# A change to a kernel

A Trainium2 kernel in raw Bass for eight cores. Each change is traced through the code before it is run; then its result is given, and at the end why.

## The inputs

From the reference program:

~~~python
kernel_name = 'mk_seq_preln_d1_jaxref_2048_e87a02'
def setup_inputs(seed: int = 0):
    np.random.seed(seed)
    _w = jnp.asarray
    def _L0_attn_setup():
        import jax, jax.numpy as jnp
        import numpy as np
        H, DH, DR = (16, 128, 64)
        DN = DH - DR
        EPS = 1e-06
        def rmsnorm(x, w):
            return x * jax.lax.rsqrt(jnp.mean(x * x, axis=-1, keepdims=True) + EPS) * w
        def apply_rope(x, f):
            B, S, Hh, dr = x.shape
            xp = x.reshape(B, S, Hh, dr // 2, 2)
            x0, x1 = (xp[..., 0], xp[..., 1])
            cos, sin = (f[..., 0], f[..., 1])
            r0 = x0 * cos - x1 * sin
            r1 = x0 * sin + x1 * cos
            return jnp.stack([r0, r1], axis=-1).reshape(B, S, Hh, dr)
        key = jax.random.key(seed)
        ks = jax.random.split(key, 6)
        B, S, D, DL = (2, 2048, 2048, 512)
        x = jax.random.normal(ks[0], (B, S, D), jnp.float32)
        pos = jnp.arange(S, dtype=jnp.float32)[:, None]
        inv = 1.0 / 10000.0 ** (jnp.arange(0, DR, 2, dtype=jnp.float32) / DR)
        theta = pos * inv
        freqs = jnp.stack([jnp.cos(theta), jnp.sin(theta)], axis=-1)
        sc = lambda k, sh: jax.random.normal(k, sh, jnp.float32) * 0.02
        wq_w = sc(ks[1], (H * DH, D))
        wq_b = jnp.zeros((H * DH,), jnp.float32)
        wkv_a_w = sc(ks[2], (DL, D))
        wkv_b_w = sc(ks[3], (2 * H * DH, DL))
        norm_w = jnp.ones((DL,), jnp.float32)
        out_w = sc(ks[4], (D, H * DH))
        out_b = jnp.zeros((D,), jnp.float32)
        return dict(x=x, freqs=freqs, wq_w=wq_w, wq_b=wq_b, wkv_a_w=wkv_a_w, wkv_b_w=wkv_b_w, norm_w=norm_w, out_w=out_w, out_b=out_b)
    _L0_attn_in = _L0_attn_setup()
    def _L0_ffn_setup():
        import jax, jax.numpy as jnp
        import numpy as np
        B, S, H, I = (1, 64, 2048, 6144)
        def _quantized_matmul(x, w, scale):
            wq = w.astype(jnp.float8_e4m3fn).astype(x.dtype)
            y = jnp.einsum('bsi,io->bso', x, wq)
            return y * scale
        key = jax.random.key(seed)
        ks = jax.random.split(key, 7)
        return {'x': jax.random.normal(ks[0], (B, S, H), dtype=jnp.float32), 'gate_w': jax.random.normal(ks[1], (H, I), dtype=jnp.float32) * 0.02, 'up_w': jax.random.normal(ks[2], (H, I), dtype=jnp.float32) * 0.02, 'down_w': jax.random.normal(ks[3], (I, H), dtype=jnp.float32) * 0.02, 'gate_scale': jax.random.uniform(ks[4], (I,), dtype=jnp.float32, minval=0.5, maxval=1.5), 'up_scale': jax.random.uniform(ks[5], (I,), dtype=jnp.float32, minval=0.5, maxval=1.5), 'down_scale': jax.random.uniform(ks[6], (H,), dtype=jnp.float32, minval=0.5, maxval=1.5)}
    _L0_ffn_in = _L0_ffn_setup()
    _d = {
        "L0_attn_x": _L0_attn_in["x"],
        "L0_attn_freqs": _L0_attn_in["freqs"],
        "L0_attn_wq_w": _L0_attn_in["wq_w"],
        "L0_attn_wq_b": _L0_attn_in["wq_b"],
        "L0_attn_wkv_a_w": _L0_attn_in["wkv_a_w"],
        "L0_attn_wkv_b_w": _L0_attn_in["wkv_b_w"],
        "L0_attn_norm_w": _L0_attn_in["norm_w"],
        "L0_attn_out_w": _L0_attn_in["out_w"],
        "L0_attn_out_b": _L0_attn_in["out_b"],
        "L0_ffn_gate_w": _L0_ffn_in["gate_w"],
        "L0_ffn_up_w": _L0_ffn_in["up_w"],
        "L0_ffn_down_w": _L0_ffn_in["down_w"],
        "L0_ffn_gate_scale": _L0_ffn_in["gate_scale"],
        "L0_ffn_up_scale": _L0_ffn_in["up_scale"],
        "L0_ffn_down_scale": _L0_ffn_in["down_scale"],
    }
    _x0 = _d["L0_attn_x"]
    _d["L0_attn_x"] = jax.random.normal(jax.random.fold_in(jax.random.key(seed), 1), (4, 2048, 2048), dtype=_x0.dtype)
    del _x0
    return _d
~~~

## The kernel

This version passes the check below. Parts that the changes do not touch are left out, as marked.

~~~python
import numpy as np
import ml_dtypes
import contextlib
import concourse.bass as bass
import concourse.mybir as mybir
from concourse.bass_utils import run_bass_kernel_spmd
from concourse.alu_op_type import AluOpType as Op
F32 = mybir.dt.float32
BF16 = mybir.dt.bfloat16
FP8 = mybir.dt.float8e4
I32 = mybir.dt.int32
AFT = mybir.ActivationFunctionType
AX = mybir.AxisListType
bfd = ml_dtypes.bfloat16
SS = 1.0 / float(np.sqrt(128.0))
SQRT_MAGIC = 0x1FBD1DF5
VW = 130
def head_plan(h):
    jobs = []
    if h < 15:
        n = h + 1
        v = [(("V", h // 4 + 1, 4 * (h % 4) + i), 4) for i in range(4)] if h < 12 else []
        jobs = [(("K", n, 0), 4), (("Q", n, 0), 16), (("K", n, 1), 4), (("K", n, 2), 4), (("Q", n, 1), 16),
                (("K", n, 3), 4), (("N", n), 3)]
        jobs += v[0:1] + [(("X", n), 1)] + v[1:2] + [(("Y", n), 1)] + v[2:]
    steps = [[] for _ in range(12)]
    ends = [[] for _ in range(12)]
    total = sum(u for _, u in jobs)
    done = 0
    s = 0
    for job, u in jobs:
        at = 0
        while at < u:
            quota = -(-(s + 1) * total // 12)
            take = min(u - at, quota - done)
            if take <= 0:
                s += 1
                continue
            steps[s].append((job, at, take))
            at += take
            done += take
        ends[s].append(job)
    if h > 0:
        steps[1].insert(0, (("O", h - 1, 1), 0, 4))
        ends[1].insert(0, ("O", h - 1, 1))
    steps[5].insert(0, (("O", h, 0), 0, 4))
    ends[5].insert(0, ("O", h, 0))
    return steps, ends
def first_plan():
    jobs = [("Q", 0, 0), ("Q", 0, 1), ("K", 0, 0), ("K", 0, 1), ("V", 0, 0), ("K", 0, 2), ("K", 0, 3), ("V", 0, 1),
            ("N", 0), ("V", 0, 2), ("V", 0, 3), ("X", 0), ("V", 0, 4), ("V", 0, 5), ("Y", 0)]
    return jobs + [("V", 0, tt) for tt in range(6, 16)]
UNITS = {"Q": 16, "K": 4, "V": 4, "N": 3, "X": 1, "Y": 1, "O": 4}
KIND_COUNT = {
    "T": lambda n, half: 2 * n + half + 1,
    "Q": lambda h, qb: 2 * h + qb + 1,
    "K": lambda h, tb: 4 * h + tb + 1,
    "V": lambda g, tt: 16 * g + tt + 1,
    "N": lambda h: h + 1,
    "X": lambda h: h + 1,
    "Y": lambda h: h + 1,
    "O": lambda h, qb: 2 * h + qb + 1,
}
def count(job):
    return KIND_COUNT[job[0]](*job[1:])
def build_nc():
    nc = bass.Bass("TRN2", target_bir_lowering=False)
    def din(name, shape, dt=F32):
        return nc.dram_tensor(name, shape, dt, kind="ExternalInput")
    xq_d = din("xq", [1024, 2048])
    xo_d = din("xo", [1024, 2048])
    wkva_d = din("wkva", [4, 128, 2048])
# ... lines 73 to 76 left out
    gu_d = din("gu", [48, 128, 4096])
    dn_d = din("dn", [4, 128, 48 * 512])
# ... lines 79 to 84 left out
    out_d = nc.dram_tensor("out", [1024, 2048], F32, kind="ExternalOutput")
    res_d = nc.dram_tensor("res_scr", [1024, 2048], F32, kind="Internal")
    es = contextlib.ExitStack()
    sem = lambda n: es.enter_context(nc.semaphore(n))
    A = bass.AP
    place = [16512]
    def at(name, cols, dt, offset):
        return nc.alloc_sbuf_tensor_at(name, [128, cols], dt, offset=offset)
    def take(nbytes):
        place[0] += nbytes
        return place[0] - nbytes
# ... lines 96 to 114 left out
    XQT = at("XQT", 16384, BF16, o_xqt)
    OT = at("OT", 16384, BF16, o_ot)
    LATT = at("LATT", 8192, BF16, o_latt)
    VB = [at("VBa", 8320, BF16, o_vb0), at("VBb", 8320, BF16, o_vb1)]
    KB = [at("KBa", 2048, BF16, o_kb), at("KBb", 2048, BF16, o_kb + 4096)]
    QB = [at("QBa", 1024, BF16, o_qb), at("QBb", 1024, BF16, o_qb + 2048)]
    WQ = [at(f"WQ{i}", 2048, BF16, o_wq + 4096 * i) for i in range(3)]
    WK = [at(f"WK{i}", 512, BF16, o_wk + 1024 * i) for i in range(2)]
    WV = [at(f"WV{i}", 2048, BF16, o_wv + 4096 * i) for i in range(2)]
    KSQ = at("KSQ", 2048, BF16, o_ksq)
    QSQ = at("QSQ", 1024, BF16, o_qsq)
    ON = [at("ONa", 512, BF16, o_on), at("ONb", 512, BF16, o_on + 1024)]
    P = [at(f"P{i}", 1024, BF16, o_p + 2048 * i) for i in range(4)]
    X = [at(f"X{i}", 2048, F32, o_ot + 8192 * i) for i in range(4)]
    XOT = [at("XOTa", 8192, BF16, o_vb0), at("XOTb", 8192, BF16, o_vb1)]
    WKVA = [at(f"WKVA{i}", 2048, BF16, o_wolo + 4096 * i) for i in range(4)]
    LATU = at("LATU", 2048, F32, o_wolo + 16384)
    LSQ = at("LSQ", 2048, BF16, o_wolo + 24576)
    RS = at("RS", 512, F32, o_wolo + 28672)
    XH = [at(f"XH{i}", 2048, BF16, o_ksq + 4096 * i) for i in range(4)]
    WO = ([at(f"WO{i}", 2048, BF16, o_wolo + 4096 * i) for i in range(8)]
          + [at(f"WO{8 + i}", 2048, BF16, o_vb0 + 4096 * i) for i in range(4)]
          + [at(f"WO{12 + i}", 2048, BF16, o_latt + 4096 * i) for i in range(4)])
    RES = [at("RES0", 2048, F32, o_wq), at("RES1", 2048, F32, o_wq + 8192), at("RES2", 2048, F32, o_kb),
# ... lines 139 to 141 left out
    W8 = [at(f"W8{i}", 4096, FP8, o_vb1 + 4096 * i) for i in range(4)]
    FUSE = at("FUSE", 49152, BF16, o_ot)
    SIL = [at(f"SIL{i}", 512, BF16, o_qb + 1024 * i) for i in range(3)]
    WD = [at("WDa", 24576, FP8, o_kb), at("WDb", 24576, FP8, o_xqt)]
    RB = [at(f"RB{i}", 512, F32, o_ksq + 2048 * i) for i in range(4)]
    OB = [at(f"OB{i}", 512, F32, o_ksq + 8192 + 2048 * i) for i in range(3)]
    OUTB = at("OUTB", 2048, F32, o_bc)
    DSC = at("DSC", 2048, F32, o_bc)
    CF = at("CF", 256, F32, o_cf)
    CB = at("CB", 512, BF16, o_cb)
    IDF, WQB, NORMW, GSC, USC = CF[:, 0:128], CF[:, 128:144], CF[:, 144:148], CF[:, 148:196], CF[:, 196:244]
    IDB, ONES, MASK = CB[:, 0:128], CB[:, 128:256], A(CB, 256, [[512, 128], [128, 2], [1, 128]])
    so = [o_small]
    def small(name, cols, dt=F32):
        so[0] += 32 * (-(-cols * 4 // 32))
        return at(name, cols, dt, so[0] - 32 * (-(-cols * 4 // 32)))
# ... lines 158 to 160 left out
    WROPE = small("WROPE", 16)
    WQBG = small("WQBG", 16)
    EPSC = small("EPSC", 2)
    BNS = [small("BNSa", 24), small("BNSb", 24)]
    MV = [small(f"MV{i}", 2) for i in range(4)]
    SD = [small("SDa", 1), small("SDb", 1)]
    RSTD = small("RSTD", 8)
    NM = small("NM", 2)
    M2 = small("M2", 1)
    DG = small("DG", 2)
    ONEF = small("ONEF", 128)
    NBS = small("NBS", 2)
    XX = small("XX", 1)
    Y0 = small("Y0", 1)
    YR = small("YR", 1)
    YT = small("YT", 1)
    NEGB = small("NEGB", 2)
    RL = small("RL", 4)
    PS = es.enter_context(nc.psum_tensor("PS", [128, 4096], F32))
    def bank(i, lo=0, hi=512):
        return PS[:, i * 512 + lo:i * 512 + hi]
    def bankb(i):
        return PS[:, i * 512:(i + 1) * 512].bitcast(BF16)
# ... lines 184 to 192 left out
    d_wo = [sem(f"d_wo{i}") for i in range(4)]
    d_r = [sem(f"d_r{i}") for i in range(4)]
    d_spill = [sem(f"d_spill{i}") for i in range(4)]
    d_gu = [sem(f"d_gu{i}") for i in range(4)]
    d_dn = [sem(f"d_dn{i}") for i in range(2)]
# ... lines 198 to 202 left out
    v_var = sem("v_var")
    v_xh = sem("v_xh")
    v_latt = sem("v_latt")
    v_q = sem("v_q")
    v_ksq = sem("v_ksq")
    v_qsq = sem("v_qsq")
    v_n = sem("v_n")
    v_x = sem("v_x")
    v_y = sem("v_y")
    v_v = sem("v_v")
# ... lines 213 to 215 left out
    v_add = sem("v_add")
# ... lines 217 to 219 left out
    s_t = sem("s_t")
# ... lines 221 to 223 left out
    s_k = sem("s_k")
    s_o = sem("s_o")
    s_exp = sem("s_exp")
    s_silu = sem("s_silu")
    g_res = sem("g_res")
    t_rope = sem("t_rope")
    t_t = sem("t_t")
    t_lat = sem("t_lat")
    t_ss = sem("t_ss")
    t_q = sem("t_q")
    t_k = sem("t_k")
    t_n = sem("t_n")
    t_x = sem("t_x")
    t_y = sem("t_y")
    t_v = sem("t_v")
    t_o = sem("t_o")
    t_s = sem("t_s")
    t_av = sem("t_av")
    t_p = sem("t_p")
    t_g = sem("t_g")
    t_u = sem("t_u")
    t_d = sem("t_d")
    ENDED = {"T": t_t, "Q": t_q, "K": t_k, "N": t_n, "X": t_x, "Y": t_y, "V": t_v, "O": t_o}
    EVICTED = {"T": s_t, "Q": v_q, "K": s_k, "N": v_n, "X": v_x, "Y": v_y, "V": v_v, "O": s_o}
    PLAN = [head_plan(h) for h in range(16)]
    order = [("T", n, half) for n in range(16) for half in range(2)] + first_plan()
    for h in range(16):
        for st in PLAN[h][0]:
            order += [job for job, lo, _ in st if lo == 0]
    order += [("O", 15, 1)]
    order += [("T", 16 + t, half) for t in range(8) for half in range(2)]
    RING = {job: i for i, job in enumerate(order)}
    def ring(job):
        return 6 + RING[job] % 2
    def ring_prev(job):
        return order[RING[job] - 2] if RING[job] >= 2 else None
    def step(gs):
        h, s = divmod(gs, 12)
        qb, j = (0, s) if s < 4 else (1, s - 4)
        off = max(0, j - 4 * qb) * 128
        return h, s, qb, j, off
    def masked(s):
        return s < 4 or s >= 8
    def mask_count(gs):
        h, s = divmod(gs, 12)
        return 8 * h + (s + 1 if s < 4 else s - 3)
    def p_ap(gs, lo, n):
        return A(P[gs % 4], lo, [[1024, 128], [512, 2], [1, n]])
    def ffn_order():
        return [(2 * g + k, qb) for g in range(24) for qb in range(2) for k in range(2)]
    FFN = ffn_order()
    FIDX = {x: i for i, x in enumerate(FFN)}
    def sync_prog(e):
        e.dma_start(out=CB[:, :], in_=cb_d.ap()[:, :]).then_inc(d_idb, 16)
        for n in range(4):
            e.dma_start(out=X[n][:, :], in_=xq_d.ap()[n * 128:(n + 1) * 128, :]).then_inc(d_x[n], 16)
        e.dma_start(out=CF[:, :], in_=cf_d.ap()[:, :]).then_inc(d_const, 16)
        e.dma_start(out=C2s[0:64, :], in_=c2_d.ap()[:, :]).then_inc(d_const, 16)
        e.dma_start(out=M2s[0:64, :], in_=m2_d.ap()[:, :]).then_inc(d_const, 16)
        for n in range(4, 16):
            src = xq_d if n < 8 else xo_d
            e.wait_ge(v_xh, n - 3)
            e.dma_start(out=X[n % 4][:, :], in_=src.ap()[(n % 8) * 128:(n % 8 + 1) * 128, :]).then_inc(d_x[n % 4], 16)
        e.dma_start(out=OUTB[:, :], in_=A(outb_d, 0, [[0, 128], [1, 2048]])).then_inc(d_outb, 16)
        for t in range(8):
            if t < 2:
                e.wait_ge(t_q, count(("Q", 15, 1)))
                e.wait_ge(t_k, count(("K", 15, 3)))
            elif t < 4:
                e.wait_ge(t_av, 192)
                e.wait_ge(t_o, 32)
            else:
                e.wait_ge(d_spill[t % 4], 16 * (t // 4))
                e.wait_ge(v_xh, 16 + t - 3)
            e.dma_start(out=RES[t % 4][:, :], in_=xq_d.ap()[t * 128:(t + 1) * 128, :]).then_inc(d_r[t % 4], 16)
            if t >= 2:
                e.wait_ge(v_add, 4 * (t - 1))
                e.dma_start(out=res_d.ap()[(t - 2) * 128:(t - 1) * 128, :],
                            in_=RES[(t - 2) % 4][:, :]).then_inc(d_spill[(t - 2) % 4], 16)
        for t in range(6, 8):
            e.wait_ge(v_add, 4 * (t + 1))
            e.dma_start(out=res_d.ap()[t * 128:(t + 1) * 128, :],
                        in_=RES[t % 4][:, :]).then_inc(d_spill[t % 4], 16)
        for i in range(4):
            e.wait_ge(d_spill[i], 32)
        e.wait_ge(v_xh, 24)
        e.dma_start(out=DSC[:, :], in_=A(dsc_d, 0, [[0, 128], [1, 2048]])).then_inc(d_dsc, 16)
        for m in range(32):
# ... lines 312 to 314 left out
            else:
                e.wait_ge(t_t, 48)
            e.dma_start(out=RB[m % 4][:, :],
                        in_=res_d.ap()[t * 128:(t + 1) * 128, db * 512:(db + 1) * 512]).then_inc(d_rb[m % 4], 16)
            if m >= 3:
                q = m - 3
# ... lines 321 to 326 left out
                        in_=OB[q % 3][:, :]).then_inc(d_ob[q % 3], 16)
        for i in range(3):
            e.wait_ge(d_ob[i], 16 * len(range(i, 32, 3)))
    def gpsimd_prog(e):
        for dl in range(4):
            e.dma_start(out=WKVA[dl][:, :], in_=wkva_d.ap()[dl, :, :]).then_inc(d_wkva[dl], 16)
        def load_wo(c0, c1):
            for c in range(c0, c1):
                e.dma_start(out=WO[c][:, :], in_=wo_d.ap()[c * 128:(c + 1) * 128, :]).then_inc(d_wo[c // 4], 16)
        for h in range(16):
            if h >= 3:
                e.wait_ge(t_q, count(("Q", h - 3, 1)))
            e.dma_start(out=WQ[h % 3][:, :], in_=wq_d.ap()[h, :, :]).then_inc(d_wq[h % 3], 16)
            if h >= 2:
                e.wait_ge(t_k, count(("K", h - 2, 3)))
            e.dma_start(out=WK[h % 2][:, :], in_=wk_d.ap()[h, :, :]).then_inc(d_wk[h % 2], 16)
            if h in (0, 1, 3, 7):
                g = (0, 1, 3, 7).index(h)
                if g >= 2:
                    e.wait_ge(t_v, count(("V", g - 2, 15)))
                e.dma_start(out=WV[g % 2][:, :], in_=wv_d.ap()[g, :, :]).then_inc(d_wv[g % 2], 16)
            if 4 <= h < 8:
                load_wo(2 * (h - 4), 2 * (h - 4) + 2)
        e.wait_ge(t_av, 144)
        load_wo(8, 12)
        e.wait_ge(t_k, count(("K", 15, 3)))
        load_wo(12, 16)
        for i in range(4):
            e.wait_ge(t_av, 192)
            e.dma_start(out=W8[i][:, :], in_=gu_d.ap()[i, :, :]).then_inc(d_gu[i], 16)
        e.wait_ge(d_outb, 16)
        for t in range(8):
            e.wait_ge(d_r[t % 4], 16 * (t // 4 + 1))
            e.tensor_tensor(RES[t % 4][:, :], RES[t % 4][:, :], OUTB[:, :], Op.add).then_inc(g_res, 1)
        for io in range(4, 48):
            last = FIDX[(io - 4, 1)]
            e.wait_ge(t_u, last + 1)
            e.dma_start(out=W8[io % 4][:, :], in_=gu_d.ap()[io, :, :]).then_inc(d_gu[io % 4], 16)
            if io == 12:
                for i in range(4):
                    e.wait_ge(d_spill[i], 32)
                e.wait_ge(v_xh, 24)
                e.dma_start(out=WD[0][:, :], in_=dn_d.ap()[0, :, :]).then_inc(d_dn[0], 16)
        e.wait_ge(t_u, 96)
        e.dma_start(out=WD[1][:, :], in_=dn_d.ap()[1, :, :]).then_inc(d_dn[1], 16)
        for db in range(2, 4):
            e.wait_ge(t_d, 8 * (db - 1))
            e.dma_start(out=WD[db % 2][:, :], in_=dn_d.ap()[db, :, :]).then_inc(d_dn[db % 2], 16)
        for i in range(2):
            e.wait_ge(d_dn[i], 32)
    def vector_prog(e):
        nch = [0]
        def chain(ins):
            nch[0] += 1
            ins.then_inc(v_chain, 1)
            e.wait_ge(v_chain, nch[0])
        def stats(n):
            e.wait_ge(d_x[n % 4], 16 * (n // 4 + 1))
            for k in range(4):
                ins = e.bn_stats(BNS[n % 2][:, 6 * k:6 * k + 6], X[n % 4][:, k * 512:(k + 1) * 512])
            chain(ins)
            e.bn_aggr(MV[n % 4][:, 0:2], BNS[n % 2][:, 0:24]).then_inc(v_var, 1)
        def normalise(n):
            e.wait_ge(s_sd, n + 1)
            e.wait_ge(v_var, n + 1)
            chain(e.reciprocal(RSTD[:, n % 8:n % 8 + 1], SD[n % 2][:, 0:1]))
            if n >= 4:
                e.wait_ge(t_t, count(("T", n - 4, 1)))
            e.tensor_scalar(XH[n % 4][:, :], X[n % 4][:, :], MV[n % 4][:, 0:1], RSTD[:, n % 8:n % 8 + 1],
                            Op.subtract, Op.mult).then_inc(v_xh, 1)
        def latent(tb):
            e.wait_ge(s_rs, tb + 1)
            chain(e.reciprocal(RS[:, :], RS[:, :]))
            for dl in range(4):
                e.wait_ge(s_lat, 4 * tb + dl + 1)
                e.tensor_mul(LATT[:, dl * 2048 + tb * 512:dl * 2048 + tb * 512 + 512],
                             LATU[:, dl * 512:(dl + 1) * 512], RS[:, :]).then_inc(v_latt, 1)
        def evict(job):
            kind = job[0]
            b = ring(job)
            if kind == "Q":
                _, h, qb = job
                e.wait_ge(t_q, count(job))
                e.tensor_scalar(QB[h % 2][:, qb * 512:(qb + 1) * 512], bank(b), WROPE[:, h:h + 1],
                                WQBG[:, h:h + 1], Op.mult, Op.add).then_inc(v_q, 1)
                if qb == 1:
                    e.wait_ge(v_q, count(job))
                    e.tensor_mul(QSQ[:, :], QB[h % 2][:, :], QB[h % 2][:, :]).then_inc(v_qsq, 1)
            elif kind == "K":
                _, h, tb = job
                if tb == 3:
                    e.wait_ge(s_k, count(job))
                    e.tensor_mul(KSQ[:, :], KB[h % 2][:, :], KB[h % 2][:, :]).then_inc(v_ksq, 1)
            elif kind == "V":
                _, g, tt = job
                e.wait_ge(t_v, count(job))
                e.tensor_copy(A(VB[g % 2], tt * 4 * VW, [[8320, 128], [VW, 4], [1, 128]]),
                              bank(b)).then_inc(v_v, 1)
            elif kind == "N":
                e.wait_ge(t_n, count(job))
                e.tensor_reduce(NM[:, 0:1], bank(b, 0, 16), AX.X, Op.max)
                e.tensor_reduce(NM[:, 1:2], bank(b, 16, 24), AX.X, Op.max).then_inc(v_n, 1)
            elif kind == "X":
                e.wait_ge(t_x, count(job))
                chain(e.tensor_reduce(M2[0:2, 0:1], PS[0:2, b * 512:b * 512 + 128], AX.X, Op.max))
                e.tensor_scalar(DG[0:2, 0:2], IDF[0:2, 0:2], M2[0:2, 0:1], None, Op.mult).then_inc(v_x, 1)
            elif kind == "Y":
                h = job[1]
                e.wait_ge(t_y, count(job))
                chain(e.tensor_copy(NBS[:, 0:2], bank(b, 0, 2)))
                chain(e.tensor_scalar(XX[:, 0:1], NBS[:, 0:1], NBS[:, 1:2], None, Op.mult))
                chain(e.tensor_scalar(Y0[:, 0:1].bitcast(I32), XX[:, 0:1].bitcast(I32), 1, None,
                                      Op.logical_shift_right))
                chain(e.tensor_scalar(Y0[:, 0:1].bitcast(I32), Y0[:, 0:1].bitcast(I32), float(SQRT_MAGIC), None,
                                      Op.add))
                chain(e.reciprocal(YR[:, 0:1], Y0[:, 0:1]))
                chain(e.scalar_tensor_tensor(YT[:, 0:1], XX[:, 0:1], YR[:, 0:1], Y0[:, 0:1], Op.mult, Op.add))
                if h >= 2:
                    e.wait_ge(s_exp, 12 * (h - 1))
                e.tensor_scalar(NEGB[:, h % 2:h % 2 + 1], YT[:, 0:1], -0.5 * SS, None, Op.mult).then_inc(v_y, 1)
        def mask(gs):
            h, s, qb, j, off = step(gs)
            if masked(s):
                e.wait_ge(s_exp, gs + 1)
                e.tensor_mul(p_ap(gs, off, 128), p_ap(gs, off, 128), MASK).then_inc(v_mask, 1)
        def heads_out(gs):
            h, s, qb, j, off = step(gs)
            if j % 2 == 0 or j < 4 * qb:
                return
            bk = (j // 2) % 2
            b = 4 + bk
            e.wait_ge(t_av, gs + 1)
            chain(e.reciprocal(RL[:, 2 * bk:2 * bk + 2], A(PS, b * 512 + 128, [[4096, 128], [256, 2]])))
            if bk == 0 and h > 0:
                e.wait_ge(t_o, count(("O", h - 1, qb)))
            for k in range(2):
                ins = e.tensor_scalar(ON[qb][:, (2 * bk + k) * 128:(2 * bk + k + 1) * 128],
                                      bank(b, 256 * k, 256 * k + 128), RL[:, 2 * bk + k:2 * bk + k + 1], None, Op.mult)
            ins.then_inc(v_on, 1)
        e.memset(EPSC[:, 0:1], 1.0e-5)
        e.memset(EPSC[:, 1:2], 1.0e-6)
# ... lines 468 to 483 left out
        latent(2)
        e.wait_ge(t_lat, 16)
        for g in range(2):
            e.memset(A(VB[g], 128, [[8320, 128], [VW, 64]]), 1.0).then_inc(v_ones, 1)
        e.wait_ge(v_wqb, 1)
        for job in first_plan():
            evict(job)
            if job == ("Q", 0, 1):
                latent(3)
        mask(0)
        for h in range(16):
            for s in range(12):
                gs = h * 12 + s
                for job in PLAN[h][1][s]:
                    if job[0] != "O":
                        evict(job)
                if gs + 1 < 192:
                    mask(gs + 1)
                heads_out(gs)
        for t in range(8):
            r = RES[t % 4]
            e.wait_ge(g_res, t + 1)
            for d in range(4):
                e.wait_ge(t_p, 4 * t + d + 1)
                e.tensor_add(r[:, d * 512:(d + 1) * 512], bank(d), r[:, d * 512:(d + 1) * 512]).then_inc(v_add, 1)
                e.wait_ge(v_add, 4 * t + d + 1)
                ins = e.bn_stats(BNS[t % 2][:, 6 * d:6 * d + 6], r[:, d * 512:(d + 1) * 512])
            chain(ins)
            e.bn_aggr(MV[t % 4][:, 0:2], BNS[t % 2][:, 0:24]).then_inc(v_var, 1)
            e.wait_ge(v_var, 16 + t + 1)
            e.wait_ge(s_sd, 16 + t + 1)
            chain(e.reciprocal(RSTD[:, t % 8:t % 8 + 1], SD[t % 2][:, 0:1]))
            if t >= 2:
                e.wait_ge(t_t, count(("T", 16 + t - 2, 1)))
            e.tensor_scalar(XH2[t % 2][:, :], r[:, :], MV[t % 4][:, 0:1], RSTD[:, t % 8:t % 8 + 1],
                            Op.subtract, Op.mult).then_inc(v_xh, 1)
        for f, (io, qb) in enumerate(FFN):
            e.wait_ge(t_u, f + 1)
            e.wait_ge(s_silu, f + 1)
            e.scalar_tensor_tensor(FUSE[:, io * 1024 + qb * 512:io * 1024 + qb * 512 + 512], bank(2 * (f % 3) + 1),
                                   USC[:, io:io + 1], SIL[f % 3][:, :], Op.mult, Op.mult).then_inc(v_fuse, 1)
        e.wait_ge(d_dsc, 16)
        for m in range(32):
# ... lines 527 to 533 left out
    def scalar_prog(e):
        def sqrt_var(n):
            e.wait_ge(v_var, n + 1)
            if n >= 2:
                e.wait_ge(v_xh, n - 1)
            e.activation(SD[n % 2][:, 0:1], MV[n % 4][:, 1:2], AFT.Sqrt, bias=EPSC[:, 0:1], scale=1.0).then_inc(s_sd, 1)
        def transposed(n):
            for half in range(2):
                job = ("T", n, half)
                e.wait_ge(t_t, count(job))
                if n < 8:
                    out = A(XQT, half * 8 * 1024 + n * 128, [[16384, 128], [1024, 8], [1, 128]])
                elif n < 16:
                    out = A(XOT[n // 4 - 2], half * 8 * 512 + (n % 4) * 128, [[8192, 128], [512, 8], [1, 128]])
                else:
                    out = A(X2T, half * 8 * 1024 + (n - 16) * 128, [[16384, 128], [1024, 8], [1, 128]])
                e.activation(out, bankb(ring(job)), AFT.Identity).then_inc(s_t, 1)
        def lat_out(tb, dl):
            e.wait_ge(t_lat, 4 * tb + dl + 1)
            if tb > 0:
                e.wait_ge(t_ss, tb)
            e.activation(LSQ[:, dl * 512:(dl + 1) * 512], bank(dl), AFT.Square).then_inc(s_lsq, 1)
            if tb > 0:
                e.wait_ge(v_latt, 4 * tb)
            e.activation(LATU[:, dl * 512:(dl + 1) * 512], bank(dl), AFT.Identity,
                         scale=NORMW[:, dl:dl + 1]).then_inc(s_lat, 1)
        def rms(tb):
            e.wait_ge(t_ss, tb + 1)
            if tb > 0:
                e.wait_ge(v_latt, 4 * tb)
            e.activation(RS[:, :], bank(4), AFT.Sqrt, bias=EPSC[:, 1:2], scale=1.0 / 512).then_inc(s_rs, 1)
        def evict(job):
            if job[0] == "K":
                _, h, tb = job
                e.wait_ge(t_k, count(job))
                e.activation(KB[h % 2][:, tb * 512:(tb + 1) * 512], bank(ring(job)), AFT.Identity).then_inc(s_k, 1)
            elif job[0] == "O":
                _, h, qb = job
                e.wait_ge(t_o, count(job))
                e.activation(OT[:, h * 1024 + qb * 512:h * 1024 + qb * 512 + 512], bankb(ring(job))[:, 0:512],
                             AFT.Identity).then_inc(s_o, 1)
        def exps(gs):
            h, s, qb, j, off = step(gs)
            w = 512 - off
            e.wait_ge(t_s, gs + 1)
            if s == 0:
                e.wait_ge(v_y, h + 1)
            if gs >= 4:
                e.wait_ge(t_av, gs - 3)
            e.activation(p_ap(gs, off, w), A(PS, (gs % 2) * 1024 + off, [[4096, 128], [512, 2], [1, w]]), AFT.Exp,
                         bias=NEGB[:, h % 2:h % 2 + 1], scale=SS).then_inc(s_exp, 1)
        e.wait_ge(d_const, 48)
        sqrt_var(0)
# ... lines 587 to 600 left out
        for job in first_plan():
# ... lines 602 to 614 left out
        for f, (io, qb) in enumerate(FFN):
# ... lines 616 to 619 left out
    def tensor_prog(e):
        def ring_free(job):
            before = ring_prev(job)
            if before is not None:
                e.wait_ge(EVICTED[before[0]], count(before))
        def transposes(n, xh):
            e.wait_ge(v_xh, n + 1)
            for half in range(2):
                job = ("T", n, half)
                ring_free(job)
                for k in range(8):
                    c = half * 8 + k
                    mm = e.matmul(bankb(ring(job))[:, k * 128:(k + 1) * 128], xh[:, c * 128:(c + 1) * 128], IDB,
                                  is_transpose=True, start=(k == 0), stop=(k == 7))
                mm.then_inc(t_t, 1)
        def xh_block(c, tb):
            if tb < 2:
                return XQT[:, c * 1024 + tb * 512:c * 1024 + tb * 512 + 512]
            return XOT[tb - 2][:, c * 512:(c + 1) * 512]
        def lat(tb, dl):
            if tb == 0:
                e.wait_ge(d_wkva[dl], 16)
            else:
                e.wait_ge(s_lat, 4 * (tb - 1) + dl + 1)
            if dl == 0:
                e.wait_ge(s_t, 8 * (tb + 1))
            for c in range(16):
                mm = e.matmul(bank(dl), WKVA[dl][:, c * 128:(c + 1) * 128], xh_block(c, tb),
                              start=(c == 0), stop=(c == 15))
            mm.then_inc(t_lat, 1)
        def sumsq(tb):
            e.wait_ge(s_lsq, 4 * tb + 4)
            if tb > 0:
                e.wait_ge(s_rs, tb)
            for dl in range(4):
                mm = e.matmul(bank(4), ONES, LSQ[:, dl * 512:(dl + 1) * 512], start=(dl == 0), stop=(dl == 3))
            mm.then_inc(t_ss, 1)
        def work(job, lo, n):
            kind = job[0]
            b = ring(job)
            last = lo + n == UNITS[kind]
            if lo == 0:
                ring_free(job)
            if kind == "Q":
                _, h, qb = job
                if lo == 0 and qb == 0:
                    e.wait_ge(d_wq[h % 3], 16 * (h // 3 + 1))
                for c in range(lo, lo + n):
                    mm = e.matmul(bank(b), WQ[h % 3][:, c * 128:(c + 1) * 128], xh_block(c, qb),
                                  start=(c == 0), stop=(c == 15))
            elif kind == "K":
                _, h, tb = job
                if lo == 0 and tb == 0:
                    e.wait_ge(d_wk[h % 2], 16 * (h // 2 + 1))
                if lo == 0 and h == 0:
                    e.wait_ge(v_latt, 4 * (tb + 1))
                for dl in range(lo, lo + n):
                    mm = e.matmul(bank(b), WK[h % 2][:, dl * 128:(dl + 1) * 128],
                                  LATT[:, dl * 2048 + tb * 512:dl * 2048 + tb * 512 + 512],
                                  start=(dl == 0), stop=(dl == 3))
            elif kind == "V":
                _, g, tt = job
                if lo == 0 and tt == 0:
                    e.wait_ge(d_wv[g % 2], 16 * (g // 2 + 1))
                if lo == 0 and g == 0:
                    e.wait_ge(v_latt, 4 * (tt // 4 + 1))
                for dl in range(lo, lo + n):
                    mm = e.matmul(bank(b), LATT[:, dl * 2048 + tt * 128:dl * 2048 + (tt + 1) * 128],
                                  WV[g % 2][:, dl * 512:(dl + 1) * 512], start=(dl == 0), stop=(dl == 3))
            elif kind == "N":
                h = job[1]
                if lo == 0:
                    e.wait_ge(v_ksq, h + 1)
                    e.wait_ge(v_qsq, h + 1)
                for k in range(8 * lo, 8 * (lo + n)):
                    sq = KSQ[:, k * 128:(k + 1) * 128] if k < 16 else QSQ[:, (k - 16) * 128:(k - 15) * 128]
                    mm = e.matmul(bank(b, k, k + 1), sq, ONES[:, 0:1], start=(k == 0), stop=(k == 23))
            elif kind == "X":
                e.wait_ge(v_n, job[1] + 1)
                mm = e.matmul(PS[0:2, b * 512:b * 512 + 128], NM[:, 0:2], IDF, start=True, stop=True)
            elif kind == "Y":
                e.wait_ge(v_x, job[1] + 1)
                mm = e.matmul(bank(b, 0, 2), ONEF[0:2, 0:128], DG[0:2, 0:2], start=True, stop=True)
            else:
                _, h, qb = job
                e.wait_ge(v_on, 4 * h + 2 * qb + 2)
                for i in range(4):
                    mm = e.matmul(bankb(b)[:, i * 128:(i + 1) * 128], ON[qb][:, i * 128:(i + 1) * 128], IDB,
                                  is_transpose=True, start=(i == 0), stop=(i == 3))
            if last:
                mm.then_inc(ENDED[kind], 1)
        def scores(gs):
            h, s, qb, j, off = step(gs)
            if s == 0:
                e.wait_ge(s_k, count(("K", h, 3)))
                e.wait_ge(v_q, count(("Q", h, 1)))
            if gs >= 2:
                e.wait_ge(s_exp, gs - 1)
            for o in range(2):
                mm = e.matmul(PS[:, (gs % 2) * 1024 + o * 512 + off:(gs % 2) * 1024 + o * 512 + 512],
                              KB[h % 2][:, o * 1024 + j * 128:o * 1024 + (j + 1) * 128],
                              QB[h % 2][:, qb * 512 + off:qb * 512 + 512], start=True, stop=True)
            mm.then_inc(t_s, 1)
        def values(gs):
            h, s, qb, j, off = step(gs)
            g = h // 4
            if s == 0 and h % 4 == 0:
                e.wait_ge(v_v, count(("V", g, 15)))
                e.wait_ge(v_ones, 2)
            if masked(s):
                e.wait_ge(v_mask, mask_count(gs))
            else:
                e.wait_ge(s_exp, gs + 1)
            i0 = max(0, j - 4 * qb)
            for i in range(i0, 4):
                bk = i // 2
                if j == 0 and i % 2 == 0 and h * 2 + qb > 0:
                    e.wait_ge(v_on, 4 * h + 2 * qb + bk - 1)
                for o in range(2):
                    mm = e.matmul(bank(4 + bk, 256 * (i % 2), 256 * (i % 2) + 129),
                                  P[gs % 4][:, o * 512 + i * 128:o * 512 + (i + 1) * 128],
                                  A(VB[g % 2], ((o * 8 + j) * 4 + h % 4) * VW, [[8320, 128], [1, 129]]),
                                  start=(j == 0 and o == 0 and i % 2 == 0),
                                  stop=(j == 4 * qb + i and o == 1), skip_group_check=True)
            mm.then_inc(t_av, 1)
        e.wait_ge(d_idb, 16)
        for n in range(4):
            transposes(n, XH[n % 4])
        e.wait_ge(v_c2, 1)
        e.matmul(bank(5, 0, 16), M2s[0:64, :], C2Q[0:64, 0:16], start=True, stop=True).then_inc(t_rope, 1)
        for tb in range(4):
            for dl in range(4):
# ... lines 752 to 757 left out
        for job in first_plan():
            work(job, 0, UNITS[job[0]])
            if job == ("Q", 0, 0):
                sumsq(3)
        scores(0)
        for h in range(16):
            for s in range(12):
                gs = h * 12 + s
                if gs + 1 < 192:
                    scores(gs + 1)
                for job, lo, n in PLAN[h][0][s]:
                    work(job, lo, n)
                values(gs)
        work(("O", 15, 1), 0, 4)
        for t in range(8):
            for d in range(4):
                if t == 0 and d == 0:
                    e.wait_ge(s_o, 32)
                    e.wait_ge(s_exp, 192)
                if t > 0:
                    e.wait_ge(v_add, 4 * (t - 1) + d + 1)
                for c in range(16):
                    if t == 0 and d == 0 and c % 4 == 0:
                        e.wait_ge(d_wo[c // 4], 64)
                    mm = e.matmul(bank(d), OT[:, c * 1024 + t * 128:c * 1024 + (t + 1) * 128],
                                  WO[c][:, d * 512:(d + 1) * 512], start=(c == 0), stop=(c == 15))
                mm.then_inc(t_p, 1)
                if t > 0 and d == 1:
                    transposes(16 + t - 1, XH2[(t - 1) % 2])
        for f, (io, qb) in enumerate(FFN):
            if qb == 0:
                e.wait_ge(d_gu[io % 4], 16 * (io // 4 + 1))
            if f == 0:
                e.wait_ge(v_add, 32)
            if f == 2:
                e.wait_ge(s_t, 48)
            if f < 2:
                e.wait_ge(s_t, 40)
            if f >= 3:
                e.wait_ge(s_silu, f - 2)
            for c in range(16):
                mm = e.matmul(bank(2 * (f % 3)), W8[io % 4][:, c * 128:(c + 1) * 128],
                              X2T[:, c * 1024 + qb * 512:c * 1024 + qb * 512 + 512], start=(c == 0), stop=(c == 15))
            mm.then_inc(t_g, 1)
            if f >= 3:
                e.wait_ge(v_fuse, f - 2)
            for c in range(16):
                mm = e.matmul(bank(2 * (f % 3) + 1), W8[io % 4][:, 2048 + c * 128:2048 + (c + 1) * 128],
                              X2T[:, c * 1024 + qb * 512:c * 1024 + qb * 512 + 512], start=(c == 0), stop=(c == 15))
            mm.then_inc(t_u, 1)
            if f == 0:
                transposes(23, XH2[1])
        e.wait_ge(v_fuse, 96)
        for m in range(32):
            db, t = divmod(m, 8)
            if t == 0:
                e.wait_ge(d_dn[db % 2], 16 * (db // 2 + 1))
            if m >= 2:
                e.wait_ge(v_out, m - 1)
            for c in range(48):
                mm = e.matmul(bank(6 + m % 2), FUSE[:, c * 1024 + t * 128:c * 1024 + (t + 1) * 128],
                              WD[db % 2][:, c * 512:(c + 1) * 512], start=(c == 0), stop=(c == 47))
            mm.then_inc(t_d, 1)
    with nc.Block() as blk:
        blk.sync(sync_prog)
        blk.gpsimd(gpsimd_prog)
# ... lines 824 to 828 left out
_NC = [None]
# ... lines 830 to 837 left out
    def strips(w, n, width):
        k = w.shape[1] // 128
        return con(w.reshape(n, width, k, 128).transpose(0, 3, 2, 1)).reshape(n, 128, k * width)
# ... lines 841 to 874 left out
def _m2_np():
    m2 = np.zeros((64, 128), dtype=np.float32)
    for i in range(32):
        for cc in range(2):
            for d in range(2):
                m2[2 * i + cc, 64 + 2 * i + d] = 1.0
    return m2
def _cb_np(h):
    i = np.arange(128)[:, None]
    j = np.arange(128)[None, :]
    cb = np.ones((128, 512), dtype=np.float32)
    cb[:, 0:128] = np.eye(128)
    cb[:, 256:384] = (i <= j)
    cb[:, 384:512] = float(h)
    return np.ascontiguousarray(cb.astype(bfd))
~~~

## The check

Each version is built for the chip and then run in the instruction-level simulator with its race detector on. The run must end, and the outputs must be finite and agree with the reference within bounds. A version can fail by a data race, a semaphore race, a deadlock, NaN or inf, wrong values, a read of memory that it has not written, or a refusal by the build. The simulator fills memory that was never written with NaN and refuses most reads of bytes that still belong to an earlier tile. The race detector takes semaphore waits and drains, with what follows from them, as order. Queue order serves between TensorE's matmuls and transposes, except in the row-tile case below; on another engine it does not order a compute instruction's write after an earlier compute instruction's read, whatever the distance. It also counts as data races, when nothing orders them, two engines on one PSUM bank and 32-partition quadrant, reads included; two matmuls from different row tiles of one tiling mode into one bank and quadrant; and two Pool instructions in which different Q7 cores both read or both write the same 16 partitions, the cores being counted from each operand's start partition. A wait on an engine's compute instruction covers its earlier compute instructions. Most reads of SBUF or PSUM bytes last written under another tensor's name are refused, padding included.

## Change 1, to the kernel above

~~~diff
--- before.py
+++ after.py
@@ -15,42 +15,49 @@
 SS = 1.0 / float(np.sqrt(128.0))
 SQRT_MAGIC = 0x1FBD1DF5
 VW = 130
+A_SPLIT = [5, 5, 6, 5, 5, 6]
 def head_plan(h):
-    jobs = []
+    steps = [[] for _ in range(12)]
+    ends = [[] for _ in range(12)]
+    def put(s, job, lo=0, n=None):
+        n = UNITS[job[0]] if n is None else n
+        steps[s].append((job, lo, n))
+        if lo + n == UNITS[job[0]]:
+            ends[s].append(job)
     if h < 15:
         n = h + 1
-        v = [(("V", h // 4 + 1, 4 * (h % 4) + i), 4) for i in range(4)] if h < 12 else []
-        jobs = [(("K", n, 0), 4), (("Q", n, 0), 16), (("K", n, 1), 4), (("K", n, 2), 4), (("Q", n, 1), 16),
-                (("K", n, 3), 4), (("N", n), 3)]
-        jobs += v[0:1] + [(("X", n), 1)] + v[1:2] + [(("Y", n), 1)] + v[2:]
-    steps = [[] for _ in range(12)]
-    ends = [[] for _ in range(12)]
-    total = sum(u for _, u in jobs)
-    done = 0
-    s = 0
-    for job, u in jobs:
-        at = 0
-        while at < u:
-            quota = -(-(s + 1) * total // 12)
-            take = min(u - at, quota - done)
-            if take <= 0:
-                s += 1
-                continue
-            steps[s].append((job, at, take))
-            at += take
-            done += take
-        ends[s].append(job)
-    if h > 0:
-        steps[1].insert(0, (("O", h - 1, 1), 0, 4))
-        ends[1].insert(0, ("O", h - 1, 1))
-    steps[5].insert(0, (("O", h, 0), 0, 4))
-    ends[5].insert(0, ("O", h, 0))
+        side = {0: [("K", n, 0)], 1: [("K", n, 1)], 2: [("K", n, 2)], 3: [("K", n, 3)], 8: [("N", n)],
+                9: [("X", n)], 10: [("Y", n)]}
+        if h < 12:
+            for i, st in enumerate((5, 7, 9, 11)):
+                side.setdefault(st, []).append(("V", h // 4 + 1, 4 * (h % 4) + i))
+    else:
+        side = {}
+    for s in range(12):
+        if h > 0 and s == 2:
+            put(s, ("O", h - 1, 1))
+        if s == 6:
+            put(s, ("O", h, 0))
+        if h < 15 and s < 6:
+            at = sum(A_SPLIT[3 * (s // 3):s])
+            first = A_SPLIT[s] // 2
+            put(s, ("Q", n, s // 3), at, first)
+            for job in side.get(s, []):
+                put(s, job)
+            put(s, ("Q", n, s // 3), at + first, A_SPLIT[s] - first)
+        else:
+            for job in side.get(s, []):
+                put(s, job)
+    if h == 15:
+        for k in range(28):
+            s = 7 + k // 6
+            put(s, ("P", 0, k // 16), k % 16, 1)
     return steps, ends
 def first_plan():
     jobs = [("Q", 0, 0), ("Q", 0, 1), ("K", 0, 0), ("K", 0, 1), ("V", 0, 0), ("K", 0, 2), ("K", 0, 3), ("V", 0, 1),
             ("N", 0), ("V", 0, 2), ("V", 0, 3), ("X", 0), ("V", 0, 4), ("V", 0, 5), ("Y", 0)]
     return jobs + [("V", 0, tt) for tt in range(6, 16)]
-UNITS = {"Q": 16, "K": 4, "V": 4, "N": 3, "X": 1, "Y": 1, "O": 4}
+UNITS = {"Q": 16, "K": 4, "V": 4, "N": 3, "X": 1, "Y": 1, "O": 4, "P": 16}
 KIND_COUNT = {
     "T": lambda n, half: 2 * n + half + 1,
     "Q": lambda h, qb: 2 * h + qb + 1,
@@ -60,6 +67,7 @@
     "X": lambda h: h + 1,
     "Y": lambda h: h + 1,
     "O": lambda h, qb: 2 * h + qb + 1,
+    "P": lambda t, d: 4 * t + d + 1,
 }
 def count(job):
     return KIND_COUNT[job[0]](*job[1:])
@@ -243,20 +251,28 @@
     t_g = sem("t_g")
     t_u = sem("t_u")
     t_d = sem("t_d")
-    ENDED = {"T": t_t, "Q": t_q, "K": t_k, "N": t_n, "X": t_x, "Y": t_y, "V": t_v, "O": t_o}
-    EVICTED = {"T": s_t, "Q": v_q, "K": s_k, "N": v_n, "X": v_x, "Y": v_y, "V": v_v, "O": s_o}
+    ENDED = {"T": t_t, "Q": t_q, "K": t_k, "N": t_n, "X": t_x, "Y": t_y, "V": t_v, "O": t_o, "P": t_p}
+    EVICTED = {"T": s_t, "Q": v_q, "K": s_k, "N": v_n, "X": v_x, "Y": v_y, "V": v_v, "O": s_o, "P": v_add}
     PLAN = [head_plan(h) for h in range(16)]
-    order = [("T", n, half) for n in range(16) for half in range(2)] + first_plan()
+    order = [(("T", n, half), 6 + half) for n in range(16) for half in range(2)]
+    order += [(job, 5 + i % 3) for i, job in enumerate(first_plan())]
     for h in range(16):
         for st in PLAN[h][0]:
-            order += [job for job, lo, _ in st if lo == 0]
-    order += [("O", 15, 1)]
-    order += [("T", 16 + t, half) for t in range(8) for half in range(2)]
-    RING = {job: i for i, job in enumerate(order)}
+            order += [(job, 6 + job[2] % 2 if job[0] == "P" else 6 if job[0] == "Q" else 7)
+                      for job, lo, _ in st if lo == 0]
+    order += [(("P", 0, 2), 6), (("P", 0, 3), 7), (("O", 15, 1), 6)]
+    order += [(("T", 16 + t, half), 6 + half) for t in range(8) for half in range(2)]
+    BANK = dict(order)
+    assert len(BANK) == len(order)
+    BEFORE = {}
+    latest = {}
+    for job, b in order:
+        BEFORE[job] = latest.get(b)
+        latest[b] = job
     def ring(job):
-        return 6 + RING[job] % 2
+        return BANK[job]
     def ring_prev(job):
-        return order[RING[job] - 2] if RING[job] >= 2 else None
+        return BEFORE[job]
     def step(gs):
         h, s = divmod(gs, 12)
         qb, j = (0, s) if s < 4 else (1, s - 4)
@@ -269,6 +285,8 @@
         return 8 * h + (s + 1 if s < 4 else s - 3)
     def p_ap(gs, lo, n):
         return A(P[gs % 4], lo, [[1024, 128], [512, 2], [1, n]])
+    def out_bank(t, d):
+        return 6 + d % 2 if t == 0 else d
     def ffn_order():
         return [(2 * g + k, qb) for g in range(24) for qb in range(2) for k in range(2)]
     FFN = ffn_order()
@@ -333,6 +351,9 @@
         def load_wo(c0, c1):
             for c in range(c0, c1):
                 e.dma_start(out=WO[c][:, :], in_=wo_d.ap()[c * 128:(c + 1) * 128, :]).then_inc(d_wo[c // 4], 16)
+        def load_wd(db, k):
+            e.dma_start(out=WD[db % 2][:, k * 4096:(k + 1) * 4096],
+                        in_=dn_d.ap()[db, :, k * 4096:(k + 1) * 4096]).then_inc(d_dn[db % 2], 16)
         for h in range(16):
             if h >= 3:
                 e.wait_ge(t_q, count(("Q", h - 3, 1)))
@@ -351,29 +372,33 @@
         load_wo(8, 12)
         e.wait_ge(t_k, count(("K", 15, 3)))
         load_wo(12, 16)
-        for i in range(4):
-            e.wait_ge(t_av, 192)
-            e.dma_start(out=W8[i][:, :], in_=gu_d.ap()[i, :, :]).then_inc(d_gu[i], 16)
         e.wait_ge(d_outb, 16)
         for t in range(8):
+            if t == 2:
+                e.wait_ge(t_av, 192)
+                for i in range(4):
+                    e.dma_start(out=W8[i][:, :], in_=gu_d.ap()[i, :, :]).then_inc(d_gu[i], 16)
             e.wait_ge(d_r[t % 4], 16 * (t // 4 + 1))
             e.tensor_tensor(RES[t % 4][:, :], RES[t % 4][:, :], OUTB[:, :], Op.add).then_inc(g_res, 1)
         for io in range(4, 48):
             last = FIDX[(io - 4, 1)]
             e.wait_ge(t_u, last + 1)
             e.dma_start(out=W8[io % 4][:, :], in_=gu_d.ap()[io, :, :]).then_inc(d_gu[io % 4], 16)
-            if io == 12:
+            if io == 14:
                 for i in range(4):
                     e.wait_ge(d_spill[i], 32)
                 e.wait_ge(v_xh, 24)
-                e.dma_start(out=WD[0][:, :], in_=dn_d.ap()[0, :, :]).then_inc(d_dn[0], 16)
+            if io in range(14, 38, 4):
+                load_wd(0, (io - 14) // 4)
         e.wait_ge(t_u, 96)
-        e.dma_start(out=WD[1][:, :], in_=dn_d.ap()[1, :, :]).then_inc(d_dn[1], 16)
+        for k in range(6):
+            load_wd(1, k)
         for db in range(2, 4):
             e.wait_ge(t_d, 8 * (db - 1))
-            e.dma_start(out=WD[db % 2][:, :], in_=dn_d.ap()[db, :, :]).then_inc(d_dn[db % 2], 16)
+            for k in range(6):
+                load_wd(db, k)
         for i in range(2):
-            e.wait_ge(d_dn[i], 32)
+            e.wait_ge(d_dn[i], 192)
     def vector_prog(e):
         nch = [0]
         def chain(ins):
@@ -490,26 +515,36 @@
             evict(job)
             if job == ("Q", 0, 1):
                 latent(3)
+        def add(t, d):
+            r = RES[t % 4]
+            if d == 0:
+                e.wait_ge(g_res, t + 1)
+            e.wait_ge(t_p, 4 * t + d + 1)
+            e.tensor_add(r[:, d * 512:(d + 1) * 512], bank(out_bank(t, d)), r[:, d * 512:(d + 1) * 512]).then_inc(v_add, 1)
+            e.wait_ge(v_add, 4 * t + d + 1)
+            ins = e.bn_stats(BNS[t % 2][:, 6 * d:6 * d + 6], r[:, d * 512:(d + 1) * 512])
+            if d == 3:
+                chain(ins)
+                e.bn_aggr(MV[t % 4][:, 0:2], BNS[t % 2][:, 0:24]).then_inc(v_var, 1)
         mask(0)
         for h in range(16):
             for s in range(12):
                 gs = h * 12 + s
                 for job in PLAN[h][1][s]:
-                    if job[0] != "O":
+                    if job[0] == "P":
+                        add(job[1], job[2])
+                    elif job[0] != "O":
                         evict(job)
                 if gs + 1 < 192:
                     mask(gs + 1)
-                heads_out(gs)
+                if gs > 0:
+                    heads_out(gs - 1)
+        heads_out(191)
         for t in range(8):
             r = RES[t % 4]
-            e.wait_ge(g_res, t + 1)
             for d in range(4):
-                e.wait_ge(t_p, 4 * t + d + 1)
-                e.tensor_add(r[:, d * 512:(d + 1) * 512], bank(d), r[:, d * 512:(d + 1) * 512]).then_inc(v_add, 1)
-                e.wait_ge(v_add, 4 * t + d + 1)
-                ins = e.bn_stats(BNS[t % 2][:, 6 * d:6 * d + 6], r[:, d * 512:(d + 1) * 512])
-            chain(ins)
-            e.bn_aggr(MV[t % 4][:, 0:2], BNS[t % 2][:, 0:24]).then_inc(v_var, 1)
+                if (t, d) != (0, 0):
+                    add(t, d)
             e.wait_ge(v_var, 16 + t + 1)
             e.wait_ge(s_sd, 16 + t + 1)
             chain(e.reciprocal(RSTD[:, t % 8:t % 8 + 1], SD[t % 2][:, 0:1]))
@@ -700,6 +735,15 @@
             elif kind == "Y":
                 e.wait_ge(v_x, job[1] + 1)
                 mm = e.matmul(bank(b, 0, 2), ONEF[0:2, 0:128], DG[0:2, 0:2], start=True, stop=True)
+            elif kind == "P":
+                _, t, d = job
+                if lo == 0 and d == 0:
+                    e.wait_ge(s_o, 31)
+                for c in range(lo, lo + n):
+                    if d == 0 and c % 4 == 0:
+                        e.wait_ge(d_wo[c // 4], 64)
+                    mm = e.matmul(bank(b), OT[:, c * 1024 + t * 128:c * 1024 + (t + 1) * 128],
+                                  WO[c][:, d * 512:(d + 1) * 512], start=(c == 0), stop=(c == 15))
             else:
                 _, h, qb = job
                 e.wait_ge(v_on, 4 * h + 2 * qb + 2)
@@ -767,22 +811,26 @@
                     scores(gs + 1)
                 for job, lo, n in PLAN[h][0][s]:
                     work(job, lo, n)
-                values(gs)
+                if gs > 0:
+                    values(gs - 1)
+        values(191)
+        work(("P", 0, 1), 12, 4)
+        work(("P", 0, 2), 0, 16)
+        work(("P", 0, 3), 0, 16)
         work(("O", 15, 1), 0, 4)
-        for t in range(8):
+        for t in range(1, 8):
             for d in range(4):
-                if t == 0 and d == 0:
+                if t == 1:
+                    e.wait_ge(s_exp, 192)
+                else:
+                    e.wait_ge(v_add, 4 * (t - 1) + d + 1)
+                if t == 4 and d == 0:
                     e.wait_ge(s_o, 32)
-                    e.wait_ge(s_exp, 192)
-                if t > 0:
-                    e.wait_ge(v_add, 4 * (t - 1) + d + 1)
                 for c in range(16):
-                    if t == 0 and d == 0 and c % 4 == 0:
-                        e.wait_ge(d_wo[c // 4], 64)
                     mm = e.matmul(bank(d), OT[:, c * 1024 + t * 128:c * 1024 + (t + 1) * 128],
                                   WO[c][:, d * 512:(d + 1) * 512], start=(c == 0), stop=(c == 15))
                 mm.then_inc(t_p, 1)
-                if t > 0 and d == 1:
+                if d == 1:
                     transposes(16 + t - 1, XH2[(t - 1) % 2])
         for f, (io, qb) in enumerate(FFN):
             if qb == 0:
@@ -811,7 +859,7 @@
         for m in range(32):
             db, t = divmod(m, 8)
             if t == 0:
-                e.wait_ge(d_dn[db % 2], 16 * (db // 2 + 1))
+                e.wait_ge(d_dn[db % 2], 96 * (db // 2 + 1))
             if m >= 2:
                 e.wait_ge(v_out, m - 1)
             for c in range(48):
~~~

### Trace

1. Hunks in order.
 - `head_plan`: fixed steps; Q split by `A_SPLIT`; head 15 gets 28 "P" units. `UNITS`/`KIND_COUNT` gain P.
 - `ENDED`/`EVICTED` gain `t_p`/`v_add`; `order` carries banks 5, 6, 7; `BEFORE` replaces `RING`; `out_bank` added.
 - gpsimd: `load_wd` in 6 chunks on `d_dn`; W8 loads moved inside the RES loop at t=2; final waits 192.
 - vector: `add(t, d)`; `heads_out` one step later.
 - tensor: "P" work; `values` one step later; t=0 projection in banks 6/7; O(15,1) after P(0,3); `d_dn` waits of 96.

2. Plan arithmetic. For s=0,1,2, `at` is 0, 5, 10 and the sizes are 5, 5, 6, so 16 units; s=3..5 repeat this for Q(n,1). K(n,0..3) run at steps 0..3, N/X/Y at 8/9/10, V at 5/7/9/11. In head 15, s=7 takes k=0..5, s=8 6..11, s=9 12..17, s=10 18..23, s=11 24..27. P(0,0) ends at s=9 and P(0,1) stops at unit 11; `work(("P", 0, 1), 12, 4)` finishes it. Each job has one lo==0 entry, so the assert holds.

3. Do the banks follow tensor order? Step 2 starts O(h-1,1), then K(n,2), both in bank 7; step 3 starts Q(n,1) in 6, then K(n,3) in 7. Q stays open in bank 6 over three steps and no other job enters 6. At the end, bank 6 runs Q(15,1), P(0,0), P(0,2), O(15,1), T(16,0), with waits `v_q` 32, `v_add` 1, `v_add` 3, `s_o` 32. Bank 7 runs O(15,0), P(0,1), P(0,3), T(16,1), with `s_o` 31, `v_add` 2, `v_add` 4. Each matches the previous reader.

4. Bank 5 in `first_plan`: 25 jobs, i%3==0 in bank 5, the last being i=24, V(0,0,15). `values(0)` also starts bank 5, with no `v_on` wait. It has `e.wait_ge(v_v, count(("V", g, 15)))` = 16, and the chain K(0,1), K(0,3), V... is held by `ring_free`. No collision.

5. Q(0,0) is the first ring job in bank 5, so `ring_prev` is None, yet the rope matmul wrote `bank(5, 0, 16)`. Who orders its reader? The reader is in left-out vector lines. Before Q(0,0) the printed code has `transposes` waiting on `v_xh` and `sumsq` waiting on `s_rs`, where `rms(tb)` waits `v_latt` 4*tb, that is after `latent(0)`. A vector reader before those is covered. Its exact place is not printed; this stays a small risk.

6. First-plan liveness: K(0,3) needs `v_latt` 16, made by `latent(3)` after the eviction of Q(0,1). Tensor has done both Qs by then, and `sumsq(3)` follows Q(0,0). K(0,1) needs `v_q` 1, V(0,0) needs `v_q` 2, K(0,2) needs `s_k` 1. No cycle.

7. Lagged `values`: at iteration gs tensor runs scores(gs+1), work, values(gs-1). `exps(gs)` waits `t_av` gs-3, so values(gs-4) is done, the last reader of P[gs%4]. That is met at iteration gs-3. scores(gs+1) needs exp(gs-1), whose own need is values(gs-5). At gs=1, values(0) needs `v_mask` 1 from `mask(0)`. Live.

8. Lagged `heads_out`: at vector iteration 12h, heads_out(12h-1) waits `t_av` 12h, which tensor gives at iteration 12h. values(12h) runs at 12h+1 and waits `v_on` 4h-1 and 4h, both reached. O(h-1,1) at step 2 waits `v_on` 4h; O(h,0) at step 6 waits 4h+2, given at vector iteration 4. Bank overlap: heads_out for j=1 reads bank 4 while values j=2 writes i=2,3 in bank 5. Clean. The end case heads_out(191) follows values(191), which needs mask(191) from iteration 190.

9. Same-step vector/tensor pairs: step 9 is X then V in bank 7; V waits `v_x`, and vector evicts X at iteration 9 before any mask(10). Step 2's K(n,2) waits `s_o`, a scalar eviction; the scalar loop is partly left out, but its inputs (`t_o`, then `t_k`) come without needing later exps.

10. Early K/Q writes. K(n,0) now evicts at head h step 0 into KB[(h+1)%2], last read by scores of head h-1. `t_k` follows those on TensorE, and a wait covers earlier instructions. QB is the same. KSQ (step 3) and QSQ (step 5) follow vector's earlier `t_n` wait. NEGB: `s_exp` 12(n-1)=12h covers head h-1.
 V(2,0) at h=4 step 5 writes VB[0]; its last reader is values(47) at iteration 48, before. Closed.

11. "P" operands: t=0 reads OT columns c*1024..+128. For c=15 that is O(15,0), count 31, waited. O(15,1) writes from column 512 on; t=4 waits `s_o` 32. WO: `d_wo` 64 each (four loads of 16) is awaited in P(0,0). WO8..11 load after `t_av` 144, WO12..15 after K(15,3). The `t_av` 192 wait now sits at t==2, so it blocks none of these loads.

12. Does vector block in `add(0,0)` at iteration 189? It needs `g_res` 1: gpsimd needs `d_outb` and `d_r[0]`; sync loads RES0 after Q(15,1) and K(15,3), both in head 14. `t_p` 1 comes at s=9. Then P(0,2) needs `v_add` 1, P(0,3) `v_add` 2, O(15,1) `v_add` 3 and `v_on` 64. RES2 waits `t_o` 32, needed only by t=2. No cycle.

13. O(15,1) now follows t=0's projection, so `t_p` 4 no longer covers its reading of ON[1]. Could XH2 or RES3 overwrite it? Sync waits `t_o` 32 for RES2/RES3. XH2's address is left out; vector first waits `s_sd` 17 from scalar, whose placement behind the O(15,1) eviction is also left out. The printed sizes leave four P tiles, 8192 bytes, free for two XH2 tiles; P's readers end before `t_p` 2. No printed line gives a conflict.

14. `add` itself: bn_stats d=0..3 use distinct BNS columns, and `chain(ins)` at d=3 covers all. Banks for t=1 are 0..3 after `s_exp` 192; for t>=2, `v_add` 4(t-1)+d+1 is the former reader. FFN banks 4/5 open after `v_add` 32, past the last `heads_out`.

15. WD chunks: io=14,18,22,26,30,34 give k=0..5, 6×4096=24576 bytes; 6×16=96 per load, 192 for two. db=2 is issued after `t_d` 8, db=3 after 16. Each wait is for the full count of what can be in flight. The spill and `v_xh` 24 gates precede k=0. W8 still follows `t_av` 192 over VBb. The cast stays on the Pool queue, as the Trainium skill's DMA page requires.

16. Weighing. No printed line gives a fault. The riskiest new access is Q(0,0) writing bank 5 after the rope result; the `v_xh`/`s_rs` chain most likely closes it. Next is the moved O(15,1), closed by `t_o` 32 for RES. The forecast is a pass.

Verdict before the run: it passes the check (chance of passing: 86 in 100).

### Result

The version passed the check. It also gave the right result on a Trainium2 chip.

## Why change 1 passed

A near version deadlocked:

~~~text
DeadlockException: Deadlock detected!
simulate(): machine quiescent with 5 timeline(s) still parked — deadlock:
  Core 0: PE waits for DVE, DVE waits for PL, PL waits for PE.
  Core 0: PE is stuck at I-8680 (EventSemaphore, just before kernel.py:782): v_mask (Sem157) is 126 and must be >= 127. DVE I-2072 (TensorTensor, kernel.py:475) would add 1, but comes 6 instructions after I-2066, where DVE is stuck; 1 more instruction would add to it.
[cut]
~~~

From that version to this one:

~~~diff
--- before.py
+++ after.py
@@ -373,9 +373,10 @@
         e.wait_ge(t_k, count(("K", 15, 3)))
         load_wo(12, 16)
-        for i in range(4):
-            e.wait_ge(t_av, 192)
-            e.dma_start(out=W8[i][:, :], in_=gu_d.ap()[i, :, :]).then_inc(d_gu[i], 16)
         e.wait_ge(d_outb, 16)
         for t in range(8):
+            if t == 2:
+                e.wait_ge(t_av, 192)
+                for i in range(4):
+                    e.dma_start(out=W8[i][:, :], in_=gu_d.ap()[i, :, :]).then_inc(d_gu[i], 16)
             e.wait_ge(d_r[t % 4], 16 * (t // 4 + 1))
             e.tensor_tensor(RES[t % 4][:, :], RES[t % 4][:, :], OUTB[:, :], Op.add).then_inc(g_res, 1)
~~~

The change makes vector run `add(0, 0)` inside head 15, so an in-loop instruction now waits for Pool's `g_res`. P(0,0) ends at k=15, in s = 7 + 15 // 6 = 9. Vector therefore meets `e.wait_ge(g_res, t + 1)` in iteration 189, ahead of `mask(190)`.

The near version's Pool queue reached `e.wait_ge(t_av, 192)` before its first RES add. Tensor's `values(190)` needs `mask_count(190)` = 120 + 10 - 3 = 127, and it would bring `t_av` only to 191. The message fits: `v_mask` is 126 and must be 127, PE waits for DVE, DVE for PL, PL for PE. It does not print the semaphores of DVE and PL, but the code gives them. I-2066 is six instructions before the multiply of `mask(190)`, and counting back through `add(0, 0)` that is the `g_res` wait. The one wait on PE in front of Pool's first RES add that is not yet met is `t_av` 192.

In this version the wait and the four W8 loads stand under `if t == 2:`. The adds for t=0 and t=1 come first. The t=0 add needs `d_outb` and `d_r[0]`, whose RES0 load waits for Q(15,1) and K(15,3), both finished in head 14. In-loop vector work needs only `g_res` 1, so the cycle is cut. The deciding rule comes from the code: a queue is held at its wait, and that wait must not need work held behind it.

The trace in hindsight. The forecast was right, by the right cause. Step 12 decided it: it asks whether vector blocks in `add(0,0)` at iteration 189 and follows `g_res` 1 back to head 14. Step 11 saw the moved wait but tied it only to the WO loads, and its "so" is wrong: the wait stood behind `load_wo(12, 16)` before the change too, so the move changes nothing for those loads. The work it would hold back is the t=0 RES add.

One slip of name: step 4's "V(0,0,15)" is the job ("V", 0, 15); its index 24 and bank 5 are right.

Steps 5 and 13 rested on left-out lines, and step 13 also guessed the place of XH2. The pass settles both doubts for the checker, and the chip run gave the right result.

To carry over. When work that waits for another engine's result is moved into an earlier loop, walk that engine's queue from the top and check that no wait in front of the result needs a later trip of the same loop.
